# Expert phase of a fused attention and mixture-of-experts kernel: slot-row loads paced by the output scatters, and a new order of the vector engine's steps per group

A Trainium2 kernel in raw Bass, reviewed for correctness before it was run.

## The reference

~~~python
import numpy as np
import jax
import jax.numpy as jnp
def _softmax(x, axis=-1):
    return jax.nn.softmax(x, axis=axis)
def _gelu(x):
    return jax.nn.gelu(x, approximate=True)
def _silu(x):
    return jax.nn.silu(x)
def _sigmoid(x):
    return jax.nn.sigmoid(x)
def _layernorm(x, axis=-1, eps=1e-05):
    m = jnp.mean(x, axis=axis, keepdims=True)
    v = jnp.var(x, axis=axis, keepdims=True)
    return (x - m) / jnp.sqrt(v + eps)
def _scatter_add(tgt, idx, src, axis=0):
    return tgt.at[idx].add(src)
def _segment_sum(src, seg, n):
    return jax.ops.segment_sum(src, seg, n)
kernel_name = 'mk_conv_attn_hybrid_d2_conv_nchw512_r2_e72106'
def setup_inputs(seed: int=0):
    np.random.seed(seed)
    _w = jnp.asarray
    def _rec_inputs():
        import jax
        import jax.numpy as jnp
        _gk = jax.random.key(seed)
        x = 7.22e-05 + 1 * jax.random.normal(jax.random.fold_in(_gk, 1), (4, 256, 32, 32), jnp.float32)
        return x
    x = _rec_inputs()
    def _L0_conv_setup():
        import jax, jax.numpy as jnp
        import numpy as np
        B, C, H, W = (4, 256, 32, 32)
        C8 = C // 8
        key = jax.random.key(seed)
        ks = jax.random.split(key, 8)
        s = 0.02
        return {'x': jax.random.normal(ks[0], (B, C, H, W), dtype=jnp.float32), 'wq': jax.random.normal(ks[1], (C8, C), dtype=jnp.float32) * s, 'bq': jax.random.normal(ks[2], (C8,), dtype=jnp.float32) * s, 'wk': jax.random.normal(ks[3], (C8, C), dtype=jnp.float32) * s, 'bk': jax.random.normal(ks[4], (C8,), dtype=jnp.float32) * s, 'wv': jax.random.normal(ks[5], (C, C), dtype=jnp.float32) * s, 'bv': jax.random.normal(ks[6], (C,), dtype=jnp.float32) * s, 'gamma': jax.random.normal(ks[7], (1,), dtype=jnp.float32)}
    _L0_conv_all = _L0_conv_setup()
    _L0_conv_in = {k: v for k, v in _L0_conv_all.items() if k in ('wq', 'bq', 'wk', 'bk', 'wv', 'bv', 'gamma')}
    del _L0_conv_all
    def _L1_attn_setup():
        import jax, jax.numpy as jnp
        import numpy as np
        B, N, D_IN, D_OUT = (8, 1024, 256, 256)
        MEM_SIZE = 32
        def make_memory(num_steps, memory_size_internal):
            i = jnp.arange(num_steps)[:, None]
            j = jnp.arange(num_steps)[None, :]
            diff = i - j
            band = (diff > 0) & (diff <= memory_size_internal - 1)
            return jnp.where(band, diff, 0).astype(jnp.float32)
        key = jax.random.key(seed)
        k1, k2, k3, k4 = jax.random.split(key, 4)
        limit = float(np.sqrt(6.0 / (D_IN + D_OUT)))
        return {'input_data': jax.random.normal(k1, (B, N, D_IN), dtype=jnp.float32), 'W1': jax.random.uniform(k2, (D_IN, D_OUT), minval=-limit, maxval=limit, dtype=jnp.float32), 'W2': jax.random.uniform(k3, (D_IN, D_OUT), minval=-limit, maxval=limit, dtype=jnp.float32), 'bias': jax.random.normal(k4, (D_OUT,), dtype=jnp.float32)}
    _L1_attn_all = _L1_attn_setup()
    _L1_attn_in = {k: v for k, v in _L1_attn_all.items() if k in ('W1', 'W2', 'bias')}
    del _L1_attn_all
    def _L1_ffn_setup():
        import jax, jax.numpy as jnp
        import numpy as np
        TOP_K = 2
        key = jax.random.key(seed)
        k1, k2, k3, k4 = jax.random.split(key, 4)
        B, S, d = (4, 1024, 256)
        E, H = (32, 64)
        x = jax.random.normal(k1, (B, S, d), dtype=jnp.float32)
        expert_sel = jax.random.normal(k2, (E, d), dtype=jnp.float32) / np.sqrt(d).astype(np.float32)
        keys = jax.random.normal(k3, (E, d, H), dtype=jnp.float32) / np.sqrt(d).astype(np.float32)
        values = jax.random.normal(k4, (E, H, d), dtype=jnp.float32) / np.sqrt(E * H).astype(np.float32)
        return {'x': x, 'expert_sel': expert_sel, 'keys': keys, 'values': values}
    _L1_ffn_all = _L1_ffn_setup()
    _L1_ffn_in = {k: v for k, v in _L1_ffn_all.items() if k in ('expert_sel', 'keys', 'values')}
    del _L1_ffn_all
    return {'x': x, 'L0_conv_wq': _L0_conv_in['wq'], 'L0_conv_bq': _L0_conv_in['bq'], 'L0_conv_wk': _L0_conv_in['wk'], 'L0_conv_bk': _L0_conv_in['bk'], 'L0_conv_wv': _L0_conv_in['wv'], 'L0_conv_bv': _L0_conv_in['bv'], 'L0_conv_gamma': _L0_conv_in['gamma'], 'L1_attn_W1': _L1_attn_in['W1'], 'L1_attn_W2': _L1_attn_in['W2'], 'L1_attn_bias': _L1_attn_in['bias'], 'L1_ffn_expert_sel': _L1_ffn_in['expert_sel'], 'L1_ffn_keys': _L1_ffn_in['keys'], 'L1_ffn_values': _L1_ffn_in['values']}
def reference(x, L0_conv_wq, L0_conv_bq, L0_conv_wk, L0_conv_bk, L0_conv_wv, L0_conv_bv, L0_conv_gamma, L1_attn_W1, L1_attn_W2, L1_attn_bias, L1_ffn_expert_sel, L1_ffn_keys, L1_ffn_values):
    import jax
    import jax.numpy as jnp
    def _L0_conv_ref(x, wq, bq, wk, bk, wv, bv, gamma):
        import jax, jax.numpy as jnp
        import numpy as np
        B, C, H, W = (4, 256, 32, 32)
        C8 = C // 8
        b, c, h, w = x.shape
        q = jnp.einsum('bchw,oc->bohw', x, wq) + bq[None, :, None, None]
        k = jnp.einsum('bchw,oc->bohw', x, wk) + bk[None, :, None, None]
        v = jnp.einsum('bchw,oc->bohw', x, wv) + bv[None, :, None, None]
        qf = q.reshape(b, c // 8, h * w)
        kf = k.reshape(b, c // 8, h * w)
        energy = jnp.einsum('bci,bcj->bij', qf, kf).reshape(b, h, w, h, w)
        attn = jax.nn.softmax(energy, axis=-1)
        out = jnp.einsum('bchk,bhwkv->bcwv', v, attn)
        return gamma * out + x
    def _L1_attn_ref(input_data, W1, W2, bias):
        import jax, jax.numpy as jnp
        import numpy as np
        B, N, D_IN, D_OUT = (8, 1024, 256, 256)
        MEM_SIZE = 32
        def make_memory(num_steps, memory_size_internal):
            i = jnp.arange(num_steps)[:, None]
            j = jnp.arange(num_steps)[None, :]
            diff = i - j
            band = (diff > 0) & (diff <= memory_size_internal - 1)
            return jnp.where(band, diff, 0).astype(jnp.float32)
        num_steps = input_data.shape[1]
        memory = make_memory(num_steps, MEM_SIZE + 1)
        h_hatt = jnp.einsum('nm,bmd->bnd', memory, input_data)
        h = jnp.einsum('bnd,de->bne', input_data, W1)
        h = h + jnp.einsum('bnd,de->bne', h_hatt, W2) + bias
        return h
    def _L1_ffn_ref(x, expert_sel, keys, values):
        import jax, jax.numpy as jnp
        import numpy as np
        TOP_K = 2
        B, S, d = x.shape
        E = keys.shape[0]
        xt = x.reshape(-1, d)
        T = xt.shape[0]
        sel = jax.nn.sigmoid(xt @ expert_sel.T)
        sel_val, sel_idx = jax.lax.top_k(sel, TOP_K)
        w = jnp.zeros((T, E), dtype=xt.dtype).at[jnp.arange(T)[:, None], sel_idx].add(sel_val)
        h = jax.nn.relu(jnp.einsum('td,edh->teh', xt, keys))
        out = jnp.einsum('teh,te,ehv->tv', h, w, values)
        return out.reshape(B, S, -1)
    def _gn(v, G=32, eps=1e-05):
        B_, C_, H_, W_ = v.shape
        g = v.reshape(B_, G, C_ // G, H_, W_)
        m = jnp.mean(g, axis=(2, 3, 4), keepdims=True)
        s = jnp.var(g, axis=(2, 3, 4), keepdims=True)
        return ((g - m) / jnp.sqrt(s + eps)).reshape(v.shape)
    def _ln_c(v, eps=1e-06):
        m = jnp.mean(v, axis=1, keepdims=True)
        s = jnp.var(v, axis=1, keepdims=True)
        return (v - m) / jnp.sqrt(s + eps)
    def _ln_t(v, eps=1e-05):
        m = jnp.mean(v, axis=-1, keepdims=True)
        s = jnp.var(v, axis=-1, keepdims=True)
        return (v - m) / jnp.sqrt(s + eps)
    def _to_tokens(v):
        B_, C_, H_, W_ = v.shape
        return v.reshape(B_, C_, H_ * W_).transpose(0, 2, 1)
    def _from_tokens(t, like):
        B_, C_, H_, W_ = like.shape
        return t.transpose(0, 2, 1).reshape(B_, C_, H_, W_)
    x = _L0_conv_ref(x, L0_conv_wq, L0_conv_bq, L0_conv_wk, L0_conv_bk, L0_conv_wv, L0_conv_bv, L0_conv_gamma)
    t = _to_tokens(x)
    t = t + _L1_attn_ref(_ln_t(t), L1_attn_W1, L1_attn_W2, L1_attn_bias)
    t = t + _L1_ffn_ref(_ln_t(t), L1_ffn_expert_sel, L1_ffn_keys, L1_ffn_values)
    x = _from_tokens(t, x)
    return x
_drawn_inputs = setup_inputs
def setup_inputs(seed=0):
    import zlib
    import numpy as np
    out = dict(_drawn_inputs(seed))
    spreads = {}
    factors = {'L0_conv_wq': 6.889,
     'L0_conv_bq': 8.0,
     'L0_conv_wk': 6.755,
     'L0_conv_bk': 8.0,
     'L1_attn_W1': 6.166,
     'L1_attn_bias': 6.704,
     'L1_ffn_expert_sel': 8.0,
     'L1_ffn_keys': 8.0,
     'L1_ffn_values': 8.0}
    for name, (base, spread) in spreads.items():
        noise = np.random.default_rng([zlib.crc32(name.encode()), seed]).standard_normal(out[name].shape)
        drawn = base * np.exp(spread * noise) if base else spread * noise
        out[name] = jnp.asarray(drawn.astype(out[name].dtype))
    for name, factor in factors.items():
        out[name] = (out[name] * factor).astype(out[name].dtype)
    return out
~~~

## The kernel before

This version passed the check below.

Parts that the change does not touch are left out, as marked.

~~~python
import concourse.bass as bass
from concourse import mybir
from contextlib import ExitStack
F32 = mybir.dt.float32
F32R = mybir.dt.float32r
BF16 = mybir.dt.bfloat16
I32 = mybir.dt.int32
U32 = mybir.dt.uint32
ALU = mybir.AluOpType
ACT = mybir.ActivationFunctionType
AX = mybir.AxisListType
P = 128
B, C, H, W = 4, 256, 32, 32
HW = H * W
N = B * HW
TB = HW // P
NT = N // P
CH = C // P
QK = C // 8
WT = P // H
KB = W // WT
REACH = 32
NE, HID = 32, 64
CAP = N + P
ROW = C + 4
ID, WEIGHT, MEAN = C, C + 1, C + 2
HALF = P // 2
SLOT_TILES = (2 * N // HALF + NE) // 2
MIN_FULL = (2 * N - NE * (P - 1)) // P
GROUP = 4
NB = 4
XB = 8
EARLY = 3
BY_ACT = 8
AHEAD = 5
FIRST_BY_SP = 2
SUMS = 4
SUM_ROWS = 8
TAIL_ROWS = 6
IN_PLACE = N - TAIL_ROWS * P
BLK = 8
LN_EPS = 1e-5
PB = NE * (HALF // BLK) // P
PR = NE * BLK // P
FILL_WARM = 6
DRAIN_WARM = 3
PLAN_WARM = 8
FIRST_WARM = 9
WARM = 14
PADROW = 2 * N
S_AV, S_TURN, S_MIX, S_NORM2, S_ROUTE, S_POS, S_SEND = 1, 2, 3, 4, 5, 6, 7
LAST = S_SEND
RB = 5
END_COPY = 6
LAST_FULL = 4
Q_STEP, K_STEP = 2, 3
def attention_moe(nc, x_cm, x_tok, wqk4, bqk4, wvT, bv, gamma, w1, w2, bias, selT, keys, values, out):
    slots_d = nc.dram_tensor("slot_rows", [NE * CAP + P, ROW], F32, kind="Internal").ap()
    with ExitStack() as ctx:
        def sb(name, shape, dt=F32):
            return ctx.enter_context(nc.sbuf_tensor(name, shape, dt))
        def ps(name, shape, dt=F32):
            return ctx.enter_context(nc.psum_tensor(name, shape, dt))
        def sem(name):
            return ctx.enter_context(nc.semaphore(name))
        wqk = sb("wqk", [P, CH, 5 * QK])
        bqk = sb("bqk", [4 * QK, 2])
        wv = sb("wv", [P, CH, C])
        gbv = sb("gbv", [P, C])
        gam = sb("gam", [P, 1])
        w12_hi = sb("w12_hi", [P, CH, 2, C], F32R)
        w12_lo = sb("w12_lo", [P, CH, 2, C], F32R)
        biasb = sb("biasb", [P, C])
        sels = sb("sels", [P, CH, NE])
        keys_s = sb("keys_s", [P, CH, NE, HID])
        values_s = sb("values_s", [P, NE, C])
        ident = sb("ident", [P, P])
        band = sb("band", [P, 2 * P])
        band_r = sb("band_r", [P, 2 * P], F32R)
        upper = sb("upper", [P, P], BF16)
        ones_b = sb("ones_b", [P, P], BF16)
        ones_f = sb("ones_f", [P, 3 * NE])
        warm = sb("warm", [P, 512], BF16)
        unused = sb("unused", [P, 1])
        iota_e = sb("iota_e", [P, 3, NE])
        lbase = sb("lbase", [P, 3, NE])
        ebase = lbase[:, 0, :]
        entry = sb("entry", [P, 2])
        out_ids = sb("out_ids", [P, NT, 2])
        pad_rows = sb("pad_rows", [P, BLK, ROW])
        half_neg = sb("half_neg", [P, 1])
        xc_or_xin = sb("xc_or_xin", [P, max(2 * CH * HW, NB * GROUP * ROW)])
        xc = xc_or_xin[:, 0:2 * CH * HW].rearrange("p (b a n) -> p b a n", b=2, a=CH)
        q_s = sb("q_s", [P, 2, TB, H])
        k_s = sb("k_s", [P, 2, WT, KB, W])
        k_once = sb("k_once", [P, KB * W])
        vT = sb("vT", [P, 2, KB, C])
        xt = sb("xt", [P, 4, C])
        prob = sb("prob", [P, 2, KB * WT, W])
        gmax = sb("gmax", [P, 2, WT * KB])
        gsum = sb("gsum", [P, 2, WT * KB])
        ginv = sb("ginv", [P, 2, WT * KB])
        t1 = sb("t1", [P, 3, C])
        t1b = sb("t1b", [P, 3, C])
        squares = sb("squares", [P, C])
        eps_col = sb("eps_col", [P, 1])
        mv1 = sb("mv1", [P, 2, 2])
        rstd1 = sb("rstd1", [P, 2, 3])
        u1 = sb("u1", [P, 2, C])
        uT_hi = sb("uT_hi", [P, 2, CH, P], F32R)
        uT_lo = sb("uT_lo", [P, 2, CH, P], F32R)
        z_hi = sb("z_hi", [P, 3, C], F32R)
        z_lo = sb("z_lo", [P, 3, C], F32R)
        z_end = sb("z_end", [P, 2, C], F32R)
        band_end = sb("band_end", [P, P], F32R)
        t2 = sb("t2", [P, NT, C])
        w12 = t2[:, NT - 2 * CH:].rearrange("p (s a) n -> p s a n", s=2)
        w12_as = t2[:, NT - 2 * CH:].rearrange("p (s a) n -> p a s n", s=2)
        mv2 = sb("mv2", [P, 2, 2])
        rstd2 = sb("rstd2", [P, 2, 3])
        rows = sb("rows", [P, RB, 2, ROW])
        u2T = sb("u2T", [P, 2, CH, P])
        ex = sb("ex", [P, 2, NE])
        ex1 = sb("ex1", [P, 2, NE])
        sig = sb("sig", [P, 2, NE])
        top = sb("top", [P, 4, 8])
        topi = sb("topi", [P, 2, 8], U32)
        hot = sb("hot", [P, 2, 2, NE])
        hotb = sb("hotb", [P, 2, NE], BF16)
        seen = sb("seen", [P, NE], BF16)
        spot = sb("spot", [P, 2, NE])
        picked = sb("picked", [P, 2, 2, NE])
        slot = sb("slot", [P, RB, 2], I32)
        full_i = sb("full_i", [P, NE], I32)
        lists = sb("lists", [P, 3, NE])
        rest = sb("rest", [P, NE])
# ... lines 137 to 168 left out
        far = 2 * GROUP * P // C
        xin_far = t2[:, far:].rearrange("p t n -> p (t n)")[:, 0:(XB - NB) * GROUP * ROW].rearrange(
            "p (b k r) -> p b k r", b=XB - NB, k=GROUP)
        dest = sb("dest", [P, 2 * NB, GROUP], I32)
        wgt = sb("wgt", [P, 2 * NB, GROUP])
# ... lines 174 to 183 left out
        yb = vT[:, :, :, :].rearrange("p a (b k) n -> p (a b) k n", k=GROUP)
        X = ps("X", [P, 2048])
        bank = [X[:, i * 512:(i + 1) * 512] for i in range(4)] + [ps(f"bank{i}", [P, 512])[:, :] for i in range(4, 8)]
        E = X.rearrange("p (w c) -> p w c", w=WT)[:, :, 0:KB * W]
        hz_p = bank[4]
        t2_p = bank[5][:, 0:C].rearrange("p (a n) -> p a n", a=CH)
        lg_p = bank[5][:, C + NE:C + 2 * NE]
        uT_p = bank[6][:, 0:C].rearrange("p (a n) -> p a n", a=CH)
        qk_p = bank[6][:, C:2 * C]
        av_p = bank[7][:, 0:C]
        v_p = bank[7][:, C:2 * C]
        first_k_p, first_q_p = [bank[4], bank[5]], bank[6][:, 0:TB * H]
        first_v_p = [bank[i][:, C:2 * C] for i in (7, 4, 5, 6)]
        BEFORE_E, BEFORE_SUM, BEFORE_E1 = 1, 3, 4
        cnt_p = bank[4][:, 0:NE]
        sched_p = bank[7][0:4, 0:P]
        T_p = [bank[q].rearrange("p (k a n) -> p k a n", k=2, a=CH) for q in range(2)]
        H_two = [bank[2 + b].rearrange("p (w k n) -> p w k n", w=GROUP // 2, k=2) for b in range(2)]
        H_half = [bank[2 + b].rearrange("p (k n) -> p k n", k=GROUP) for b in range(2)]
        Y_p = [[bank[i + side].rearrange("p (k n) -> p k n", k=GROUP // 2) for side in range(2)] for i in (6, 4)]
        ld_wqk, ld_bqk, ld_first = sem("ld_wqk"), sem("ld_bqk"), [sem(f"ld_first{c}") for c in range(2)]
        ld_wv, ld_wmix, ld_bcast, ld_keys = sem("ld_wv"), sem("ld_wmix"), sem("ld_bcast"), sem("ld_keys")
        ld_xc = [sem(f"ld_xc{i}") for i in range(2)]
        ld_xt = [sem(f"ld_xt{i}") for i in range(4)]
        pick_step, next_step, spare_done, warm_ready = sem("pick_step"), sem("next_step"), sem("spare_done"), sem("warm_ready")
        const_raw, const_done, gbv_done = sem("const_raw"), sem("const_done"), sem("gbv_done")
        k_spread = sem("k_spread")
        q_mm, k_mm, q_out, k_out, v_mm, v_out = sem("q_mm"), sem("k_mm"), sem("q_out"), sem("k_out"), sem("v_mm"), sem("v_out")
        e_mm, max_done, centred, exp_done = sem("e_mm"), sem("max_done"), sem("centred"), sem("exp_done")
        sum_done, inv_done, prob_done, av_mm = sem("sum_done"), sem("inv_done"), sem("prob_done"), sem("av_mm")
        t1_done, mv1_done, ve1_done = sem("t1_done"), sem("mv1_done"), sem("ve1_done")
        rstd1_done, u1_done, t1b_done = sem("rstd1_done"), sem("u1_done"), sem("t1b_done")
        w_hi_done, w_lo_done, uT_hi_done = sem("w_hi_done"), sem("w_lo_done"), sem("uT_hi_done")
        uT_mm, uT_lo_done, hz_mm, h_mm, t2_done = sem("uT_mm"), sem("uT_lo_done"), sem("hz_mm"), sem("h_mm"), sem("t2_done")
        band_done, z_hi_done, z_lo_done = sem("band_done"), sem("z_hi_done"), sem("z_lo_done")
        z_ended, end_clear = [sem(f"z_ended{i}") for i in range(2)], sem("end_clear")
        mv2_done, ve2_done, rstd2_done = sem("mv2_done"), sem("ve2_done"), sem("rstd2_done")
        u2_done, u2_copied, u2T_mm, u2T_out = sem("u2_done"), sem("u2_copied"), sem("u2T_mm"), sem("u2T_out")
        lg_mm, ex_done, ex1_done, sig_done = sem("lg_mm"), sem("ex_done"), sem("ex1_done"), sem("sig_done")
        top_done, topi_done, hot_done = sem("top_done"), sem("topi_done"), sem("hot_done")
        hotb_done, pos_mm, seen_done, spot_done = sem("hotb_done"), sem("pos_mm"), sem("seen_done"), sem("spot_done")
        picked_done, slot_done, cols_done = sem("picked_done"), sem("slot_done"), sem("cols_done")
        scattered = [sem(f"scattered{i}") for i in range(RB)]
        cnt_mm, plan, padr_done = sem("cnt_mm"), sem("plan"), sem("padr_done")
        sched_done, sched_mm, sched_out = sem("sched_done"), sem("sched_mm"), sem("sched_out")
        ld_rows = [sem(f"ld_rows{i}") for i in range(XB)]
        nmr1_done, nmr2_done, pads_done = sem("nmr1_done"), sem("nmr2_done"), sem("pads_done")
        mean_done, rebuilt = sem("mean_done"), sem("rebuilt")
        zeroed = sem("zeroed")
        cols_out, T_mm, T_out, H_mm, hid_out = sem("cols_out"), sem("T_mm"), sem("T_out"), sem("H_mm"), sem("hid_out")
        keys_out, values_out, Y_mm, y_out = sem("keys_out"), sem("values_out"), sem("Y_mm"), sem("y_out")
        y_sent = [sem(f"y_sent{i}") for i in range(NB)]
        stored = sem("stored")
        ld_tail, tail_added, tail_stored = [sem(f"ld_tail{r}") for r in range(2)], sem("tail_added"), sem("tail_stored")
        def after(eng, s, n):
            if n > 0:
                eng.wait_ge(s, n)
        def loaded(eng, regs, words, largest):
            eng.reg_load(regs, words)
            return [eng.snap(r, min_val=0, max_val=largest) for r in regs]
        GROUPS = SLOT_TILES // GROUP
        NO_PAD_GROUPS = MIN_FULL // GROUP
        WHOLE_GROUPS = (2 * N - NE * HALF) // P // GROUP
        def parts(n):
            return 1 if n < WHOLE_GROUPS else 2
        def rows_loaded(n):
            return 16 * GROUP * sum(parts(m) for m in range(n % XB, n + 1, XB))
        def row_buffer(n):
            return xin[:, n % XB] if n % XB < NB else xin_far[:, n % XB - NB]
        def tail_rows(r):
            return out[r * N + IN_PLACE:(r + 1) * N, :].rearrange("(p k) e -> p (k e)", k=TAIL_ROWS)
        def tail_half(i):
            return slice(i * TAIL_ROWS * C // 2, (i + 1) * TAIL_ROWS * C // 2)
        def sent_before(n):
            return 16 * GROUP * (n // NB)
        def side_of(k):
            return slice((k % 2) * HID, (k % 2 + 1) * HID)
        def entries(what, n):
            at = n * 2 * GROUP
            part = 2 * what + at // P
            return sched_i[part:part + 1, at % P:at % P + 2 * GROUP]
        def proj_work(s):
            b, j = s // TB + 1, s % TB
            return (b, j) if s >= 0 and b < B else None
        def end_copied(t):
            return 0 <= t < NT - LAST_FULL and t % TB < TB - 1
        def ends_copied(t):
            return len([n for n in range(t % 2, t + 1, 2) if end_copied(n)])
        def k_made(b):
            return 2 + b
        def tile(s, lag):
            return s - lag if 0 <= s - lag < NT else None
        def tiles(s, lag):
            if lag not in (S_MIX, S_NORM2, S_ROUTE):
                return [s - lag] if 0 <= s - lag < NT else []
            if s - lag == NT - 2:
                return [NT - 2, NT - 1]
            return [s - lag] if 0 <= s - lag < NT - 2 else []
        def hz_at(t):
            return bank[1 + t % 2] if t >= NT - 2 else hz_p
        def u2T_at(t):
            return bank[3][:, 0:C].rearrange("p (a n) -> p a n", a=CH) if t == NT - 1 else t2_p
        def pos_at():
            return bank[0][:, C:C + NE]
        def h_at(t):
# ... lines 289 to 299 left out
        def _(sp):
# ... lines 301 to 316 left out
                after(sp, e_mm, TB * (b - 1))
                for c in range(WT):
                    for g in range(WT):
                        sp.dma_start(k_s[c * QK:(c + 1) * QK, b % 2, g].rearrange("p j v -> p (j v)"),
                                     k_once[g * QK:(g + 1) * QK, :]).then_inc(k_spread, 16)
            def copy_end(t):
                sp.wait_ge(z_lo_done, t + 1)
                after(sp, h_mm, t)
                for part, z in enumerate((z_hi, z_lo)):
                    sp.dma_start(z_end[part * REACH:(part + 1) * REACH, t % 2, :].bitcast(F32),
                                 z[P - REACH:P, t % 3, :].bitcast(F32)).then_inc(z_ended[t % 2], 16)
            for t in range(NT):
                if t == 4:
                    sp.dma_start(keys_s[:, :, :, :], keys.rearrange("(a p) e h -> p a e h", p=P)).then_inc(ld_keys, 16)
                    for side in range(2):
                        sp.dma_start(values_s[side * HID:(side + 1) * HID, :, :], values).then_inc(ld_keys, 16)
                if t >= 4:
                    sp.wait_ge(t1_done, t - 3)
                sp.dma_start(xt[:, t % 4, :], x_tok[t * P:(t + 1) * P, :]).then_inc(ld_xt[t % 4], 16)
                if end_copied(t - END_COPY):
                    copy_end(t - END_COPY)
                if t % TB == TB - 1 and t // TB + 1 < B:
                    spread_k(t // TB + 1)
                b = t // TB + 2
                if t % TB == 4 and 2 <= b < B:
                    sp.wait_ge(v_mm, v_no(b - 2, KB - 1) + 1)
                    sp.wait_ge(q_mm, b - 1)
                    sp.wait_ge(k_mm, k_made(b - 2))
                    sp.dma_start(xc[:, b % 2, :, :],
                                 x_cm[:, b * HW:(b + 1) * HW].rearrange(half, p=P)).then_inc(ld_xc[b % 2], 16)
            for t in range(NT - END_COPY, NT):
                if end_copied(t):
                    copy_end(t)
            sp.wait_ge(const_done, 1)
            sp.dma_start(slots_d[NE * CAP:NE * CAP + P, :], pad_rows[:, 0, :]).then_inc(spare_done, 16)
            sp.wait_ge(spare_done, 16)
            sp.wait_ge(sched_out, 1)
            starts = [sp.alloc_register(f"start{k}") for k in range(2 * GROUP)]
            def load_group(n):
                if n == 0:
                    start = loaded(sp, starts[:FIRST_BY_SP], entries(1, n)[:, 0:2 * FIRST_BY_SP:2], NE * CAP)
                    for i in range(RB):
                        sp.wait_ge(scattered[i], 2 * 16 * len(range(i, NT, RB)))
                elif parts(n) == 1:
                    start = loaded(sp, starts[:GROUP], entries(1, n)[:, ::2], NE * CAP)
                else:
                    start = loaded(sp, starts[:2 * (GROUP - 1)], entries(1, n)[:, 0:2 * (GROUP - 1)], NE * CAP)
                if n == NB:
                    sp.wait_ge(u2_copied, NT)
                if n >= XB:
                    sp.wait_ge(cols_out, 2 * (n - XB) + 2)
                    sp.wait_ge(rebuilt, n - XB + 1)
                for k in range(FIRST_BY_SP if n == 0 else GROUP - 1 if n >= BY_ACT else GROUP):
                    if parts(n) == 1:
                        sp.dma_start(row_buffer(n)[:, k, :], slots_d[bass.ds(start[k], P), :]).then_inc(ld_rows[n % XB], 16)
                    else:
                        for r in range(2):
                            sp.dma_start(row_buffer(n)[r * HALF:(r + 1) * HALF, k, :],
                                         slots_d[bass.ds(start[2 * k + r], HALF), :]).then_inc(ld_rows[n % XB], 16)
            for n in range(GROUPS):
                if n == NO_PAD_GROUPS:
                    sp.wait_ge(pads_done, 16 * (PB + PR))
                load_group(n)
            for i in range(NB):
                sp.wait_ge(y_sent[i], sent_before(GROUPS))
            sp.dma_start(tail[:, 0], tail_rows(0)).then_inc(ld_tail[0], 16)
            sp.wait_ge(tail_added, 1)
            sp.wait_ge(stored, 16 * SUMS)
            sp.dma_start(tail_rows(0)[:, tail_half(0)], tail[:, 0, tail_half(0)]).then_inc(tail_stored, 16)
            sp.wait_ge(tail_stored, 32)
        @block.gpsimd
        def _(pool):
            g = nc.gpsimd
            g.memset(ident[:, :], 0.0).then_inc(const_raw, 1)
            g.memset(upper[:, :], 1.0).then_inc(const_raw, 1)
            g.iota(band[:, :], pattern=[[1, 2 * P]], base=0, channel_multiplier=-1,
                   allow_small_or_imprecise_dtypes=True).then_inc(const_raw, 1)
            g.memset(pad_rows[:, :, :], 0.0).then_inc(const_raw, 1)
            g.memset(half_neg[:, :], -0.5)
            g.memset(eps_col[:, :], LN_EPS)
            g.memset(ones_b[:, :], 1.0)
            g.memset(ones_f[:, :], 1.0)
            g.memset(seen[:, :], 0.0)
            g.memset(rows[:, :, 1, MEAN:MEAN + 2], 0.0)
            g.iota(iota_e[:, :, :], pattern=[[0, 3], [1, NE]], base=0, channel_multiplier=0, allow_small_or_imprecise_dtypes=True)
            g.iota(ebase[:, :], pattern=[[CAP, NE]], base=0, channel_multiplier=0, allow_small_or_imprecise_dtypes=True)
            g.iota(entry[:, :], pattern=[[P, 2]], base=0, channel_multiplier=1, allow_small_or_imprecise_dtypes=True)
            g.iota(at_row[:, :], pattern=[[HALF * P, 2]], base=0, channel_multiplier=HALF, allow_small_or_imprecise_dtypes=True)
            g.memset(rowt[:, 3 * NE:3 * NE + 1], float(NE * CAP))
            g.memset(next_e[:, :, :], 1.0).then_inc(next_step, 1)
            pool.wait_ge(next_step, 1)
            g.memset(next_e[:, 0:2, NE - 1:NE], 1.0 - NE)
            g.memset(next_e[:, 2:3, NE - 1:NE], 0.0).then_inc(next_step, 1)
            for cols, pick, per in ((PB, pick_b, HALF // BLK), (PR, pick_r, BLK)):
                g.memset(pick[:, :, :], 1.0).then_inc(pick_step, 1)
            for n, (cols, pick, per) in enumerate(((PB, pick_b, HALF // BLK), (PR, pick_r, BLK))):
                pool.wait_ge(pick_step, 2 + 2 * n)
                g.affine_select(out=pick[:, :, :], in_=pick[:, :, :], compare_op=ALU.is_ge, fill=0.0, base=0,
                                pattern=[[P, cols], [-per, NE]], channel_multiplier=1).then_inc(pick_step, 1)
                pool.wait_ge(pick_step, 3 + 2 * n)
                g.affine_select(out=pick[:, :, :], in_=pick[:, :, :], compare_op=ALU.is_ge, fill=0.0, base=per - 1,
                                pattern=[[-P, cols], [per, NE]], channel_multiplier=-1).then_inc(pick_step, 1)
            g.iota(ebase_b[:, 0, :], pattern=[[CAP // BLK - HALF // BLK, NE]], base=0, channel_multiplier=0,
                   allow_small_or_imprecise_dtypes=True)
            g.iota(ebase_b[:, 1, :], pattern=[[CAP // BLK, NE]], base=0, channel_multiplier=0,
# ... lines 422 to 483 left out
                    g.tensor_tensor(w12_lo[:, :, :, :], w12_as, w12_hi[:, :, :, :].bitcast(F32),
                                    ALU.subtract).then_inc(w_lo_done, 1)
            def first_row(t):
                rows_complete(t)
                scatter_rows(t, 0)
            def second_row(t):
                scatter_rows(t, 1)
            send(NT - 8)
            first_factors(NT - 2)
            send(NT - 7)
            first_row(NT - 6)
            first_factors(NT - 1)
            second_factors(NT - 4)
            second_row(NT - 6)
            second_factors(NT - 3)
            send(NT - 5)
            second_factors(NT - 2)
            send(NT - 4)
            second_factors(NT - 1)
            send(NT - 3)
            send(NT - 2)
            send(NT - 1)
            pool.wait_ge(u2_copied, 2 * GROUP * P // C)
            for r in range(2):
                g.memset(hT_half[r * HID:(r + 1) * HID, :, :, (1 - r) * HALF:(2 - r) * HALF], 0.0).then_inc(zeroed, 1)
            pool.wait_ge(padr_done, 2)
            blocks_d = slots_d.rearrange("(n k) c -> n (k c)", k=BLK)
            def fill_block(c):
                g.indirect_dma_start(
                    out=blocks_d, out_offset=bass.IndirectOffsetOnAxis(ap=pad_b_i[:, c:c + 1], axis=0),
                    in_=pad_rows[:, :, :].rearrange("p k c -> p (k c)"), in_offset=None,
                    bounds_check=NE * CAP // BLK - 1, oob_is_err=False).then_inc(pads_done, 16)
            def fill_row(c):
                g.indirect_dma_start(
                    out=slots_d, out_offset=bass.IndirectOffsetOnAxis(ap=pad_r_i[:, c:c + 1], axis=0),
                    in_=pad_rows[:, 0, :], in_offset=None,
                    bounds_check=NE * CAP - 1, oob_is_err=False).then_inc(pads_done, 16)
            for c in range(PR):
                fill_row(c)
            def send_group(n):
                pool.wait_ge(cols_out, 2 * n + 2)
                for k in range(GROUP):
                    pool.wait_ge(y_out, GROUP * n + k + 1)
                    g.indirect_dma_start(
                        out=out, out_offset=bass.IndirectOffsetOnAxis(ap=dest[:, n % (2 * NB), k:k + 1], axis=0),
                        in_=yb[:, n % NB, k, :], in_offset=None,
                        bounds_check=2 * N - 1, oob_is_err=False).then_inc(y_sent[n % NB], 16)
            pool.wait_ge(ld_rows[1], rows_loaded(1))
            for c in range(PB):
                fill_block(c)
            for n in range(GROUPS):
                send_group(n)
            for i in range(NB):
                pool.wait_ge(y_sent[i], sent_before(GROUPS))
            sums_d = [out[r * N:r * N + IN_PLACE, :].rearrange("(c n k) e -> c n (k e)", c=SUMS, k=SUM_ROWS) for r in range(2)]
            for c in range(SUMS):
                g.dma_start(sums_d[0][c], sums_d[1][c], accum_op=ALU.add,
                            max_dma_last_dim=4 * SUM_ROWS * C).then_inc(stored, 16)
        @block.scalar
        def _(act):
            a = nc.scalar
            def q_evac(b, src):
                act.wait_ge(q_mm, b + 1)
                after(act, e_mm, TB * (b - 1))
                a.activation(q_s[:, b % 2].rearrange("p t h -> p (t h)"), src, ACT.Identity, bias=bqk[:, 1:2]).then_inc(q_out, 1)
            def k_evac(b):
                act.wait_ge(k_mm, k_made(b))
                after(act, k_spread, 16 * WT * WT * (b - 1))
                a.activation(k_once.rearrange("p (j v) -> p j v", j=KB), qk_p.rearrange("p (v j) -> p j v", j=KB), ACT.Identity, bias=bqk[:, 0:1]).then_inc(k_out, 1)
            act.wait_ge(warm_ready, 1)
            a.activation(unused[:, :], warm[:, 0:1], ACT.Identity)
            act.wait_ge(ld_bqk, 16)
            q_evac(0, first_q_p)
            def first_norm(t):
                act.wait_ge(nmr1_done, t + 1)
                after(act, uT_mm, t - 1)
                a.activation(u1[:, t % 2], t1[:, t % 3], ACT.Identity, bias=rstd1[:, t % 2, 2:3],
                             scale=rstd1[:, t % 2, 1:2]).then_inc(u1_done, 1)
            def squared(x, mv_t, rstd_t, t, x_done, rstd_done, mv_done, ve_done):
                act.wait_ge(x_done, t + 1)
                after(act, ve_done, t)
                a.activation(squares[:, :], x, ACT.Square, bias=mv_t[:, 0:1], scale=-float(C),
                             accum_out=mv_t[:, 1:2]).then_inc(mv_done, 1)
                act.wait_ge(mv_done, t + 1)
                after(act, rstd_done, t - 1)
                a.activation(rstd_t[:, 0:1], mv_t[:, 1:2], ACT.Identity, bias=eps_col[:, 0:1], scale=1.0 / C ** 3).then_inc(ve_done, 1)
            def first_squares(t):
                squared(t1[:, t % 3], mv1[:, t % 2], rstd1[:, t % 2], t, t1_done, rstd1_done, mv1_done, ve1_done)
            def second_squares(t):
                squared(t2[:, t], mv2[:, t % 2], rstd2[:, t % 2], t, t2_done, rstd2_done, mv2_done, ve2_done)
            def turned(t):
                act.wait_ge(uT_mm, t + 1)
                after(act, hz_mm, t - 1)
                a.activation(uT_hi[:, t % 2], uT_p, ACT.Copy).then_inc(uT_hi_done, 1)
            def z_high(t):
                act.wait_ge(hz_mm, t + 1)
                after(act, h_mm, t - 1)
                if end_copied(t - 3):
                    act.wait_ge(z_ended[(t - 3) % 2], 32 * ends_copied(t - 3))
                a.activation(z_hi[:, t % 3], z_at(t), ACT.Copy).then_inc(z_hi_done, 1)
            def second_turned(t):
                act.wait_ge(u2T_mm, t + 1)
                after(act, lg_mm, t - 1)
                a.activation(u2T[:, t % 2], u2T_at(t), ACT.Copy).then_inc(u2T_out, 1)
            def logits_exp(t):
# ... lines 589 to 692 left out
            def residual(n):
                after(act, y_sent[n % NB], sent_before(n))
                act.wait_ge(ld_rows[n % XB], rows_loaded(n))
                for k in range(GROUP):
                    done = a.activation(yb[:, n % NB, k, :], row_buffer(n)[:, k, 0:C], ACT.Identity,
# ... lines 698 to 701 left out
            def load_last_tile(n):
                start = loaded(act, last_starts[:parts(n)], entries(1, n)[:, 2 * GROUP - 2:2 * GROUP - 2 + parts(n)], NE * CAP)
                if n == BY_ACT:
                    act.wait_ge(pads_done, 16 * (PB + PR))
                act.wait_ge(cols_out, 2 * (n - XB) + 2)
                act.wait_ge(rebuilt, n - XB + 1)
                for r in range(parts(n)):
                    size = P // parts(n)
                    a.dma_start(row_buffer(n)[r * size:(r + 1) * size, GROUP - 1, :],
                                slots_d[bass.ds(start[r], size), :]).then_inc(ld_rows[n % XB], 16)
            def keys_copied(n):
                expert = loaded(act, experts, entries(0, n), NE - 1)
# ... lines 714 to 752 left out
        def _(dve):
# ... lines 754 to 1015 left out
            v.tensor_tensor(over_r[:, :], pad_r[:, 0, :], pad_r[:, 1, :], ALU.is_ge).then_inc(plan, 1)
            dve.wait_ge(plan, 32)
            v.scalar_tensor_tensor(out=pad_b_i[:, :], in0=over_b[:, :], scalar=float(NE * CAP), in1=pad_b[:, 0, :],
                                   op0=ALU.mult, op1=ALU.add).then_inc(padr_done, 1)
            v.scalar_tensor_tensor(out=pad_r_i[:, :], in0=over_r[:, :], scalar=float(NE * CAP), in1=pad_r[:, 0, :],
                                   op0=ALU.mult, op1=ALU.add).then_inc(padr_done, 1)
            def hidden(n):
                dve.wait_ge(H_mm, n + 1)
                if n >= 2:
                    dve.wait_ge(Y_mm, n - 1)
                for r in range(2):
                    side = side_of(r)
                    if parts(n) == 1:
                        v.tensor_scalar(hT[side, n % 2], H_two[n % 2][side, :, r, :], 0.0, None, ALU.max).then_inc(hid_out, 1)
                    else:
                        tokens = slice(r * HALF, (r + 1) * HALF)
                        v.tensor_scalar(hT_half[side, n % 2, :, tokens], H_half[n % 2][side, :, tokens], 0.0, None,
                                        ALU.max).then_inc(hid_out, 1)
            def columns(n):
                dve.wait_ge(ld_rows[n % XB], rows_loaded(n))
                after(dve, y_sent[n % NB], sent_before(n - NB))
                v.tensor_copy(dest[:, n % (2 * NB), :], row_buffer(n)[:, :, ID]).then_inc(cols_out, 1)
                v.tensor_copy(wgt[:, n % (2 * NB), :], row_buffer(n)[:, :, WEIGHT]).then_inc(cols_out, 1)
            def weighted(n):
                dve.wait_ge(cols_out, 2 * n + 2)
                dve.wait_ge(rebuilt, n + 1)
                dve.wait_ge(Y_mm, n + 1)
                for k in range(GROUP):
                    v.scalar_tensor_tensor(out=yb[:, n % NB, k, :], in0=Y_p[n % 2][k % 2][:, k // 2, :],
                                           scalar=wgt[:, n % (2 * NB), k:k + 1], in1=yb[:, n % NB, k, :],
                                           op0=ALU.mult, op1=ALU.add).then_inc(y_out, 1)
            experts = [dve.alloc_register(f"values_expert{k}") for k in range(2 * GROUP)]
            def values_copied(n):
                expert = loaded(dve, experts, entries(0, n), NE - 1)
                if n >= 2:
                    dve.wait_ge(Y_mm, n - 1)
                for k in range(GROUP):
                    for r in range(parts(n)):
                        side = side_of(k if parts(n) == 1 else r)
                        into = vv[side, n % 2, k // 2, 0, :] if parts(n) == 1 else vv_half[side, n % 2, k, :]
                        done = v.tensor_copy(into, values_s[side, bass.ds(expert[2 * k + r], 1), :].rearrange("p e n -> p (e n)"))
                done.then_inc(values_out, 1)
            dve.wait_ge(ld_keys, 48)
            for i in range(RB):
                dve.wait_ge(scattered[i], 2 * 16 * len(range(i, NT, RB)))
            values_copied(0)
            for n in range(EARLY):
                columns(n)
                hidden(n)
                weighted(n)
                values_copied(n + 1)
            for n in range(EARLY, GROUPS):
                if n > EARLY:
                    weighted(n - 1)
                hidden(n)
                columns(n)
                if n + 1 < GROUPS:
                    values_copied(n + 1)
            weighted(GROUPS - 1)
            for r in range(2):
                dve.wait_ge(ld_tail[r], 16)
            for i in range(2):
                v.tensor_tensor(tail[:, 0, tail_half(i)], tail[:, 0, tail_half(i)], tail[:, 1, tail_half(i)],
                                ALU.add).then_inc(tail_added, 1)
        @block.tensor
        def _(pe):
            m = nc.tensor
            def first_k_proj(c):
                for a in range(CH):
                    mm = m.matmul(first_k_p[c], wqk[:, a, 0:4 * QK], xc[:, 0, a, c * 512:(c + 1) * 512],
                                  start=(a == 0), stop=(a == CH - 1))
                mm.then_inc(k_mm, 1)
            def k_proj(b):
                for a in range(CH):
                    tokens = xc[:, b % 2, a, :].rearrange("p (v j g) -> p g v j", g=WT, j=KB)
                    for g in range(WT):
                        mm = m.matmul(qk_p[g * QK:(g + 1) * QK, :], wqk[:, a, 0:QK], tokens[:, g],
                                      start=(a == 0), stop=(a == CH - 1))
                mm.then_inc(k_mm, 1)
            def q_proj(b, dst):
                for a in range(CH):
                    tokens = xc[:, b % 2, a, :].rearrange("p (t w h) -> p w t h", w=WT, h=H)
                    for c in range(WT):
                        mm = m.matmul(dst[c * QK:(c + 1) * QK, :], wqk[:, a, 4 * QK:5 * QK], tokens[:, c],
                                      start=(a == 0), stop=(a == CH - 1))
                mm.then_inc(q_mm, 1)
            def v_proj(b, j, dst):
                if b > 0 and j == 0:
                    pe.wait_ge(ld_xc[b % 2], xc_loads(b))
                terms = [(xc[:, b % 2, a, j * P:(j + 1) * P], wv[:, a, :]) for a in range(CH)]
                for i, (x, w) in enumerate(terms):
                    mm = m.matmul(dst, x, w, start=(i == 0), stop=(i == len(terms) - 1))
                mm.then_inc(v_mm, 1)
            def first_v_proj(j):
                after(pe, v_out, max(0, j + 1 - len(first_v_p)))
                if j == 1:
                    pe.wait_ge(k_out, 1)
                elif j == 2:
                    pe.wait_ge(k_out, 2)
                elif j == 3:
                    pe.wait_ge(q_out, 1)
                v_proj(0, j, first_v_p[j % len(first_v_p)])
            pe.wait_ge(warm_ready, 1)
            for _ in range(FIRST_WARM):
                m.matmul(bank[7], warm[:, 0:P], warm[:, :], start=True, stop=True)
            pe.wait_ge(ld_wqk, 16)
            for c in range(2):
                pe.wait_ge(ld_first[c], 16)
# ... lines 1124 to 1299 left out
            def transposes(n):
                pe.wait_ge(ld_rows[n % XB], rows_loaded(n))
                for q in range(2):
                    if n >= 1:
# ... lines 1304 to 1307 left out
                    mm.then_inc(T_mm, 1)
            def hidden(n):
                pe.wait_ge(T_out, 2 * n + 2)
                pe.wait_ge(keys_out, n + 1)
# ... lines 1312 to 1338 left out
            for n in range(EARLY):
                hidden(n)
                transposes(n + 1)
                outputs(n)
            transposes(EARLY + 1)
            for n in range(EARLY, GROUPS):
                hidden(n)
                if n > EARLY:
                    outputs(n - 1)
# ... lines 1348 to 1350 left out
def kernel(**inputs):
# ... lines 1352 to 1356 left out
    laid = {
# ... lines 1358 to 1360 left out
        "bqk4": np.stack([np.tile(a["L0_conv_bk"], 4), np.tile(a["L0_conv_bq"], 4)], axis=1),
# ... lines 1362 to 1373 left out
    args = [nc.dram_tensor(k, v.shape, mybir.dt.from_np(v.dtype), kind="ExternalInput").ap() for k, v in laid.items()]
    args.append(nc.dram_tensor("out", [2 * N, C], F32, kind="ExternalOutput").ap())
# ... lines 1376 to 1380 left out
~~~

## The change

The expert loop streams 20 groups of four slot tiles through eight row buffers and scatters the results with indirect DMAs from GpSimd. The change holds back each of SP's row loads from group 8 on until GpSimd has issued the scatters of the group six earlier. GpSimd reports this through a small memset that raises `burst_issued` after each burst. VectorE now evacuates the hidden activations and copies the id and weight columns of group n before it finishes the outputs of group n-1, so that TensorE and the loads are released sooner.

~~~diff
--- before.py
+++ after.py
@@ -34,8 +34,9 @@
 BY_ACT = 8
 AHEAD = 5
 FIRST_BY_SP = 2
 SUMS = 4
+LOADS_AFTER = 3
 SUM_ROWS = 8
 TAIL_ROWS = 6
 IN_PLACE = N - TAIL_ROWS * P
 BLK = 8
@@ -80,8 +81,9 @@
         upper = sb("upper", [P, P], BF16)
         ones_b = sb("ones_b", [P, P], BF16)
         ones_f = sb("ones_f", [P, 3 * NE])
         warm = sb("warm", [P, 512], BF16)
+        tick = sb("tick", [P, 1])
         unused = sb("unused", [P, 1])
         iota_e = sb("iota_e", [P, 3, NE])
         lbase = sb("lbase", [P, 3, NE])
         ebase = lbase[:, 0, :]
@@ -232,8 +234,9 @@
         zeroed = sem("zeroed")
         cols_out, T_mm, T_out, H_mm, hid_out = sem("cols_out"), sem("T_mm"), sem("T_out"), sem("H_mm"), sem("hid_out")
         keys_out, values_out, Y_mm, y_out = sem("keys_out"), sem("values_out"), sem("Y_mm"), sem("y_out")
         y_sent = [sem(f"y_sent{i}") for i in range(NB)]
+        burst_issued = sem("burst_issued")
         stored = sem("stored")
         ld_tail, tail_added, tail_stored = [sem(f"ld_tail{r}") for r in range(2)], sem("tail_added"), sem("tail_stored")
         def after(eng, s, n):
             if n > 0:
@@ -365,8 +368,9 @@
                     sp.wait_ge(u2_copied, NT)
                 if n >= XB:
                     sp.wait_ge(cols_out, 2 * (n - XB) + 2)
                     sp.wait_ge(rebuilt, n - XB + 1)
+                    sp.wait_ge(burst_issued, n - XB + LOADS_AFTER)
                 for k in range(FIRST_BY_SP if n == 0 else GROUP - 1 if n >= BY_ACT else GROUP):
                     if parts(n) == 1:
                         sp.dma_start(row_buffer(n)[:, k, :], slots_d[bass.ds(start[k], P), :]).then_inc(ld_rows[n % XB], 16)
                     else:
@@ -532,8 +536,9 @@
             for c in range(PB):
                 fill_block(c)
             for n in range(GROUPS):
                 send_group(n)
+                g.memset(tick[:, :], 0.0).then_inc(burst_issued, 1)
             for i in range(NB):
                 pool.wait_ge(y_sent[i], sent_before(GROUPS))
             sums_d = [out[r * N:r * N + IN_PLACE, :].rearrange("(c n k) e -> c n (k e)", c=SUMS, k=SUM_ROWS) for r in range(2)]
             for c in range(SUMS):
@@ -1064,12 +1069,12 @@
                 hidden(n)
                 weighted(n)
                 values_copied(n + 1)
             for n in range(EARLY, GROUPS):
+                hidden(n)
+                columns(n)
                 if n > EARLY:
                     weighted(n - 1)
-                hidden(n)
-                columns(n)
                 if n + 1 < GROUPS:
                     values_copied(n + 1)
             weighted(GROUPS - 1)
             for r in range(2):
~~~

## The check

The check is the build for the chip, then a run in the instruction-level simulator with its race detector on. The run must end, and the outputs must be finite and agree with the reference within bounds. The ways it can end:

A. it passes
B. a data race: two accesses to the same memory (SBUF, PSUM or DRAM) that nothing orders, a PSUM bank conflict among them
C. a semaphore race: a wait that different increments can meet, or an increment or clear that is not ordered with a wait and can change what the wait sees
D. deadlock or hang: instructions wait on each other for ever, whether the build finds the cycle, the simulator stops, or the run times out
E. NaN or inf turns up in an output or on the way
F. wrong values: finite, but they differ from the reference by more than the check allows
G. a read of memory that was never written or still holds another tile's data, or an access out of bounds
H. the build refuses the kernel: no space, an operand or instruction that the hardware rules do not allow, or a check of the builder such as low-precision accumulation
I. the chip stops the program with an error

## The review, before the run

**Constants.** SLOT_TILES = 80, so GROUPS = 20. XB = 8, NB = 4, NO_PAD_GROUPS = 8, WHOLE_GROUPS = 12.

**Count of the new semaphore.** GpSimd raises `burst_issued` once per `send_group`, 20 times in all. SP waits for `n - XB + LOADS_AFTER` = n-5 with n = 8..19, so for 3..14. Every value is reached, and only GpSimd increments it. No ambiguity.

**Deadlock through the load gate.** `load_group(n)` now needs `send_group(n-6)`, hence `weighted(n-6)`. In the new order that follows, from n = 9 on, DVE `hidden(n-5)` and `columns(n-5)`, which need loads up to n-4. All are older than n. At n = 8, `pads_done` needs 16*(2+2) = 64. GpSimd issues those fills before any `send_group`, and of the row loads they need at most `rows_loaded(1)`. No cycle found.

**Deadlock through the DVE swap.** `weighted(n-1)` waits for `Y_mm >= n`. TensorE runs `outputs(n-1)` after its own `hidden(n)`, so `H_mm >= n+1` was already implied. `columns(n)` needs `ld_rows`, already required by `transposes(n)`, and the scatters of n-8, whose `weighted` is long past. The swap adds no backward dependency.

**PSUM.** `hidden(n)` reads bank 2 + n%2. `outputs` alternates banks 6/7 and 4/5. Even if the Y banks were protected only through `hid_out`, `hidden(m)` still follows `weighted(m-2)`, the last reader of that pair. The omitted TensorE lines are not needed for this.

**hT, vv, yb.** `hidden(n)` still waits for `Y_mm >= n-1`. `values_copied(n+1)` keeps its place and its wait. `residual(n)` still waits for `sent_before(n)`. Safe.

**dest and wgt.** There are eight slots. `columns(n)` waits for `sent_before(n - NB)`, so the scatters of n-8 have landed and `weighted(n-8)` is over. `weighted(n-1)` reads another slot and waits for `cols_out >= 2n`. Safe.

**Row buffers.** `hidden` stays ahead of `columns` in the main loop, so `cols_out` still implies that TensorE's transposes are done. `rebuilt` covers ACT. The new wait only tightens this.

**Numerics.** The arithmetic and its operands are unchanged. The swap alters neither rounding nor indices.

**Space and semaphores.** `tick` adds 4 bytes per partition plus padding. The visible tensors sum to roughly 200 KiB of about 208 KiB usable, and part of the allocation list is omitted, so a small risk remains. Named semaphores number about 120.

**The new scratch `tick`.** Least trust goes to `g.memset(tick[:, :], 0.0).then_inc(burst_issued, 1)`. All 20 trips write the same 128 x 1 words.

Between two of these writes GpSimd waits only for `cols_out` and `y_out`, which DVE raises. It never waits for `burst_issued`. The indirect road back is too late. Memset i gives value i+1, which releases SP's `load_group(i+6)`. That reaches DVE's `columns(i+6)`, while memset i+1 needs only `weighted(i+1)`. So no semaphore path orders the end of memset i before the start of memset i+1.

The waits on `cols_out` and `y_out` hold back later instructions but do not show that memset i completed. The Trainium skill's GPSIMD Engine Reference says that completion gates whatever waits on the instruction's semaphore and does not hold back the next Pool instruction. Each core rewrites its own partitions with zero, so the values cannot suffer, but a happens-before checker can still report write against write.

The kernel's own setup treats this pattern as needing a wait: `next_e` is filled, `pool.wait_ge(next_step, 1)` follows, and only then is part of it overwritten. DVE likewise waits on its own `plan`. If the detector accepts in-order writes of one engine, nothing else here fails. A column per group, or `pool.wait_ge(burst_issued, n)` before the memset, would close it.

Chances: A 42, B 47, C 2, D 3, E 0.5, F 1, G 1, H 3, I 0.5.

Forecast: B

## The result

The version failed with a data race.

~~~text
RaceCondition: Serialization hazard (Pool instruction with Q7 core 0 writing SBUF partitions 64-79 then Pool instruction with Q7 core 4 writing SBUF partitions 64-79): the earlier instruction is Pool instruction #296 and engine Pool is only synchronized with Pool instructions through #288 when the current instruction issues; two Q7 cores both reading, or both writing, the same 16 SBUF partitions at the same time can corrupt data and hang the Pool engine (seen on trn2 hardware). Make the Pool engine wait for the earlier instruction's completion before it issues the current one.
Earlier instruction:
I-1772 :  PL Memset out=[dt.float32@t2_set+524288:[[8192, 64], [128, 8], [1, 64]]] mode=Const constant=0  update:S[zeroed]++1
Current instruction:
I-1804 :  PL Memset out=[dt.float32@tick_set:[[1, 128], [1, 1]]] mode=Const constant=0  update:S[burst_issued]++1
~~~

## The repair

A later version passed the same check. Against the failing version:

~~~diff
--- before.py
+++ after.py
@@ -531,19 +531,24 @@
                     g.indirect_dma_start(
                         out=out, out_offset=bass.IndirectOffsetOnAxis(ap=dest[:, n % (2 * NB), k:k + 1], axis=0),
                         in_=yb[:, n % NB, k, :], in_offset=None,
                         bounds_check=2 * N - 1, oob_is_err=False).then_inc(y_sent[n % NB], 16)
             pool.wait_ge(ld_rows[1], rows_loaded(1))
             for c in range(PB):
                 fill_block(c)
             for n in range(GROUPS):
                 send_group(n)
-                g.memset(tick[:, :], 0.0).then_inc(burst_issued, 1)
+                if n <= GROUPS - 1 - XB + LOADS_AFTER - 1:
+                    if n == 0:
+                        pool.wait_ge(zeroed, 2)
+                    else:
+                        pool.wait_ge(burst_issued, n)
+                    g.memset(tick[0:1, :], 0.0).then_inc(burst_issued, 1)
             for i in range(NB):
                 pool.wait_ge(y_sent[i], sent_before(GROUPS))
             sums_d = [out[r * N:r * N + IN_PLACE, :].rearrange("(c n k) e -> c n (k e)", c=SUMS, k=SUM_ROWS) for r in range(2)]
             for c in range(SUMS):
                 g.dma_start(sums_d[0][c], sums_d[1][c], accum_op=ALU.add,
                             max_dma_last_dim=4 * SUM_ROWS * C).then_inc(stored, 16)
         @block.scalar
         def _(act):
             a = nc.scalar
~~~

## Why

**The pair.** The tool names two Pool memsets. The current one is I-1804, which writes `tick_set` over 128 partitions. It is the added line `g.memset(tick[:, :], 0.0).then_inc(burst_issued, 1)`.

The earlier one is I-1772, which updates `zeroed`. Its offset is 524288 and its partition step is 8192. Since 524288 / 8192 = 64, it covers partitions 64 to 127 from column 0. That is the `r = 1` pass of `g.memset(hT_half[r * HID:(r + 1) * HID, :, :, (1 - r) * HALF:(2 - r) * HALF], 0.0).then_inc(zeroed, 1)`.

**Why they clash.** The two tensors are different (`t2_set` and `tick_set`), so this is not a dispute over the same bytes. The rule is about which Q7 core serves which 16 partitions.

By the message, core 0 writes partitions 64-79 in the earlier memset. The cores are therefore counted from the instruction's start partition. In the tick memset, which starts at partition 0, core 4 writes 64-79. Two cores may then be writing the same 16 partitions at once.

**Why nothing orders them.** After the zeroing, Pool waits on `padr_done`, `ld_rows[1]`, `cols_out` and `y_out`, and issues indirect DMAs. No printed Pool line in the failing version waits for `zeroed`. The tool finds Pool synchronized only through #288, while the zeroing is #296.

In the version before, the printed Pool stream held only waits and DMA issues after the zeroing. The tick is the first compute instruction behind it. What Pool has synchronized with can only grow, so a checker that stops at its first error must have stopped at the tick of trip 0. That is inferred, not printed.

**What the repair does.** `if n == 0: pool.wait_ge(zeroed, 2)` makes Pool wait until both zeroing memsets have completed before the first tick issues. This is what the message asks for. It is a real cure, because it supplies the missing order.

`tick[0:1, :]` limits the write to one partition. Core 0 would then touch only the group 0-15, which the `r = 1` memset never writes and which core 0 itself serves in the `r = 0` memset. By the message's wording this alone might also have removed the reported pair. That is not run.

`pool.wait_ge(burst_issued, n)` orders each later tick after the one before. Trips 0 to n-1 give exactly n increments, so the value is right. It does not bear on the reported pair, and no run shows whether the checker would have complained of tick against tick, where each core rewrites its own partitions.

The condition `n <= GROUPS - 1 - XB + LOADS_AFTER - 1` is n <= 20 - 1 - 8 + 3 - 1 = 13. It leaves 14 ticks, and the largest wait on SP is 19 - 8 + 3 = 14. It only drops ticks that nobody waits for.

The new order on VectorE and `sp.wait_ge(burst_issued, n - XB + LOADS_AFTER)` are untouched by the repair and passed with it.

**Not settled.** No run separates the wait on `zeroed` from the narrower tick. Which instruction #288 is cannot be read from the message.

## On a chip

The tool message says that such an overlap can corrupt data and hang the Pool engine, and that this was seen on trn2 hardware; the Trainium skill's GPSIMD Engine Reference agrees that consecutive Pool instructions are no barrier between the Q7 cores. Nothing shown runs this kernel on a chip, and the waits on `ld_rows[1]` and `y_out` in between may give the zeroing time to finish, so harm is possible but not shown.

## The review in hindsight

The letter and the line were right: the review put least trust in the tick memset and chose B on the ground that a Pool instruction is not held back by the completion of an earlier one. The pair it named was wrong. It wrote "All 20 trips write the same 128 x 1 words" and looked only at tick against tick, never at the last Pool compute instruction in front of the first tick.

Its sentence "Each core rewrites its own partitions with zero, so the values cannot suffer" holds for tick against tick, but it does not cover an earlier instruction with another start partition. The `hT_half` memset further up in the Pool block starts at partition 64 when `r` is 1 and raises `zeroed`, and no printed Pool line waits for `zeroed`. Listing the Pool compute instructions backward from the tick, with their start partitions, would have brought up the real pair; the message is what shows that the cores are counted from the start partition.

Neither of its remedies would have met the report. A column per group still covers 128 partitions. `pool.wait_ge(burst_issued, n)` at trip 0 is a wait for 0 and holds nothing back.

## What to carry to other kernels

When a compute instruction is added to the Pool queue, look back to the last Pool compute instructions and compare start partitions as well as addresses. Two instructions that start at different partitions can put different Q7 cores on the same 16 partitions, even in unrelated tensors. DMA issues and waits on other engines in between do not by themselves show that the earlier instruction completed, so wait for its own semaphore. Check the first trip of such a loop separately, because a wait on the loop's own counter is empty there.
